# A change to a kernel

A Trainium2 kernel in raw Bass. Each change is traced through the code before it is run; then its result is given, and at the end why.

## The inputs

From the reference program:

~~~python
kernel_name = 'mk_decoder_preln_d4_seqx_r8_af9fd2'
~~~

The reference program's inputs, by name, type and shape:

~~~text
x: float32 [4, 256, 128]
ctx_768: float32 [4, 1601, 96]
mask_BxS_bf1: bool [4, 256]
mask_BxS2_bf1: bool [4, 1601]
L0_attn_Wq: float32 [128, 128]
L0_attn_Wk: float32 [128, 128]
L0_attn_Wv: float32 [128, 128]
L0_attn_Wo: float32 [128, 128]
L0_attn_ln_g: float32 [128]
L0_attn_ln_b: float32 [128]
L0_attn_head_scales: float32 [8]
L0_attn_head_dirs: float32 [8, 3]
L0_xattn_Wq: float32 [128, 1024]
L0_xattn_Wk: float32 [96, 1024]
L0_xattn_Wv: float32 [96, 1024]
L0_xattn_Wout: float32 [1024, 128]
L0_xattn_bout: float32 [128]
L0_ffn_w1: float32 [512, 128]
L0_ffn_b1: float32 [512]
L0_ffn_w2: float32 [128, 512]
L0_ffn_b2: float32 [128]
L1_attn_W_qkv: float32 [384, 128]
L1_attn_W_out: float32 [128, 128]
L1_xattn_Wq: float32 [128, 128]
L1_xattn_bq: float32 [128]
L1_xattn_Wk: float32 [96, 128]
L1_xattn_bk: float32 [128]
L1_xattn_Wv: float32 [96, 128]
L1_xattn_bv: float32 [128]
L1_xattn_Wo: float32 [128, 128]
L1_xattn_bo: float32 [128]
L1_ffn_gate_w: float32 [16, 128]
L1_ffn_w1: float32 [16, 128, 512]
L1_ffn_w2: float32 [16, 512, 128]
L2_attn_Wq1: float32 [128, 128]
L2_attn_Wq2: float32 [128, 128]
L2_attn_Wk1: float32 [128, 128]
L2_attn_Wk2: float32 [128, 128]
L2_attn_Wv: float32 [128, 256]
L2_attn_Wc: float32 [256, 128]
L2_attn_lq1: float32 [16, 8]
L2_attn_lk1: float32 [16, 8]
L2_attn_lq2: float32 [16, 8]
L2_attn_lk2: float32 [16, 8]
L2_xattn_Wq: float32 [128, 128]
L2_xattn_Wk: float32 [96, 128]
L2_xattn_Wv: float32 [96, 128]
L2_xattn_W_film_in: float32 [128, 256]
L2_xattn_b_film_in: float32 [256]
L2_xattn_W_film_out: float32 [128, 256]
L2_xattn_b_film_out: float32 [256]
L2_xattn_g_norm_in: float32 [128]
L2_xattn_b_norm_in: float32 [128]
L2_xattn_g_norm_out: float32 [128]
L2_xattn_b_norm_out: float32 [128]
L2_xattn_g_ffn: float32 [128]
L2_xattn_b_ffn: float32 [128]
L2_xattn_W1: float32 [128, 512]
L2_xattn_b1: float32 [512]
L2_xattn_W2: float32 [512, 128]
L2_xattn_b2: float32 [128]
L2_xattn_log_dt: float32 [128]
L2_xattn_A_re: float32 [128, 64]
L2_xattn_A_im: float32 [128, 64]
L2_xattn_C_re: float32 [128, 64]
L2_xattn_C_im: float32 [128, 64]
L2_xattn_D_skip: float32 [128]
L2_xattn_mod_gate: float32 []
L2_ffn_conv_w: float32 [128, 128, 3]
L2_ffn_conv_b: float32 [128]
L2_ffn_wqkv: float32 [384, 128]
L2_ffn_bqkv: float32 [384]
L2_ffn_wo: float32 [128, 128]
L2_ffn_bo: float32 [128]
L2_ffn_ln1_g: float32 [128]
L2_ffn_ln1_b: float32 [128]
L2_ffn_gate_w: float32 [128, 8]
L2_ffn_gate_b: float32 [8]
L2_ffn_w1: float32 [8, 128, 512]
L2_ffn_b1: float32 [8, 512]
L2_ffn_w2: float32 [8, 512, 128]
L2_ffn_b2: float32 [8, 128]
L2_ffn_ln2_g: float32 [128]
L2_ffn_ln2_b: float32 [128]
L3_attn_ln1_w: float32 [128]
L3_attn_ln1_b: float32 [128]
L3_attn_ln2_w: float32 [128]
L3_attn_ln2_b: float32 [128]
L3_attn_modr_w1: float32 [128, 32]
L3_attn_modr_b1: float32 [32]
L3_attn_modr_w2: float32 [32, 1]
L3_attn_modr_b2: float32 [1]
L3_attn_m_in_w: float32 [128, 512]
L3_attn_m_conv_w: float32 [256, 4]
L3_attn_m_conv_b: float32 [256]
L3_attn_m_xproj_w: float32 [256, 33]
L3_attn_m_out_w: float32 [256, 128]
L3_attn_moe_r_w: float32 [128, 8]
L3_attn_moe_r_b: float32 [8]
L3_attn_moe_w1: float32 [8, 128, 512]
L3_attn_moe_b1: float32 [8, 512]
L3_attn_moe_w2: float32 [8, 512, 128]
L3_attn_moe_b2: float32 [8, 128]
L3_xattn_W_d2v: float32 [128, 96]
L3_xattn_b_d2v: float32 [128]
L3_xattn_W_img: float32 [128, 128]
L3_xattn_b_img: float32 [128]
L3_xattn_W_txt: float32 [128, 128]
L3_xattn_b_txt: float32 [128]
L3_xattn_W_att0: float32 [64, 128]
L3_xattn_b_att0: float32 [64]
L3_xattn_W_att1: float32 [64, 128]
L3_xattn_b_att1: float32 [64]
L3_xattn_W_f1: float32 [512, 256]
L3_xattn_b_f1: float32 [512]
L3_xattn_W_f2: float32 [128, 512]
L3_xattn_b_f2: float32 [128]
L3_ffn_ln1_g: float32 [128]
L3_ffn_ln1_b: float32 [128]
L3_ffn_ln2_g: float32 [128]
L3_ffn_ln2_b: float32 [128]
L3_ffn_Wq: float32 [128, 128]
L3_ffn_bq: float32 [128]
L3_ffn_Wk: float32 [128, 128]
L3_ffn_bk: float32 [128]
L3_ffn_Wv: float32 [128, 128]
L3_ffn_bv: float32 [128]
L3_ffn_Wo: float32 [128, 128]
L3_ffn_bo: float32 [128]
L3_ffn_Wr: float32 [128, 8]
L3_ffn_br: float32 [8]
L3_ffn_e_w1: float32 [8, 128, 512]
L3_ffn_e_b1: float32 [8, 512]
L3_ffn_e_w2: float32 [8, 512, 128]
L3_ffn_e_b2: float32 [8, 128]
~~~

## The kernel

This version passes the check below. Parts that the changes do not touch are left out, as marked.

~~~python
from contextlib import ExitStack, contextmanager
import concourse.bass as bass
import numpy as np
from concourse import mybir
F32 = mybir.dt.float32
BF16 = mybir.dt.bfloat16
U8 = mybir.dt.uint8
I32 = mybir.dt.int32
ALU = mybir.AluOpType
ACT = mybir.ActivationFunctionType
X = mybir.AxisListType.X
RADD = bass.bass_isa.ReduceOp.add
RMAX = bass.bass_isa.ReduceOp.max
P = 128
B, S, C = 4, 256, 128
# ... lines 16 to 18 left out
CTX, CD = 1601, 96
JT = (CTX + P - 1) // P
JLAST = CTX - (JT - 1) * P
CHUNKS = [(c, min(512, CTX - c)) for c in range(0, CTX, 512)]
# ... lines 23 to 25 left out
class Core:
    def __init__(self, nc, ctx, dram):
        self.nc, self.ctx, self.dram = nc, ctx, dram
        self.turn = 0
        self.banks = [[ctx.enter_context(nc.semaphore(f"bank{b}_signal{i}")) for i in range(SIGNALS)]
# ... lines 31 to 34 left out
        self.zT = self.sb("z_columns", [P, N])
# ... lines 36 to 48 left out
        self.ps = ctx.enter_context(nc.psum_tensor("banks", [P, 8, 512], F32))
    def sb(self, name, shape, dt=F32, ctx=None):
        return (ctx or self.ctx).enter_context(self.nc.sbuf_tensor(name, shape, dt))
# ... lines 52 to 54 left out
        self.turn = 1 - self.turn
# ... lines 56 to 62 left out
    def loop(self, count):
        with self.nc.Fori(0, count) as i:
            turn = self.turn
# ... lines 66 to 71 left out
        self.engine, self.done, self.n = engine, done, 0
# ... lines 73 to 155 left out
def linear_columns(k, jobs):
    items = [(j, half) for j in jobs for half in range(2)]
    with k.stage() as (block, signal):
        product, by_act, by_dve = signal(), signal(), signal()
        def freed(eng, n):
            m = n - 8
            if m >= 0:
                eng.wait_ge(by_act if m % 2 else by_dve, m // 2 + 1)
# ... lines 164 to 172 left out
        def _(act):
            for n, ((dst, parts, bias, scale, func), half) in enumerate(items):
                if n % 2:
                    act.wait_ge(product, n + 1)
                    act.activation(dst[:, half * 512:(half + 1) * 512], k.ps[0:dst.shape[0], n % 8, :],
                                   func or ACT.Identity, bias=0.0 if bias is None else bias,
                                   scale=scale).then_inc(by_act, 1)
# ... lines 180 to 195 left out
def linear_rows(k, parts, write, width, row=None):
# ... lines 197 to 218 left out
def self_attention(k, ctx_name, qT, kT, v, y, heads, dv, causal=True):
# ... lines 220 to 228 left out
    with ExitStack() as ctx:
# ... lines 230 to 238 left out
        with k.stage() as (block, signal):
            scanned, reduced, turned, shifted, scored, exped, summed, copied, upright, recip, normed = (signal() for _ in range(11))
# ... lines 241 to 254 left out
            def _(pe):
# ... lines 256 to 272 left out
                def score(u):
                    pe.wait_ge(shifted, u + 1)
                    if u:
                        pe.wait_ge(copied, u)
# ... lines 277 to 290 left out
                    mm.then_inc(scored, 1)
                def turn(u):
                    pe.wait_ge(reduced, seen[u])
                    for s in range(len(units[u][2])):
                        mm = pe.transpose(k.ps[:, s, spare], low[:, u % 2, s, :], k.ident[:])
                    mm.then_inc(turned, 1)
# ... lines 297 to 314 left out
                pe.wait_ge(copied, len(units))
# ... lines 316 to 320 left out
            def _(act):
                for u, (b, g, segments) in enumerate(units):
                    act.wait_ge(scored, u + 1)
# ... lines 324 to 328 left out
                    act.copy(yT[:, first:first + n, g, :], k.ps[:, 4:4 + n, spare]).then_inc(copied, 1)
            @block.vector
            def _(dve):
                for u, (b, g, segments) in enumerate(units):
# ... lines 333 to 339 left out
                    if u >= 2:
                        dve.wait_ge(scored, u - 1)
# ... lines 342 to 346 left out
                for t in range(TILES):
# ... lines 348 to 351 left out
                    dve.tensor_tensor(y[:, t], o[:, :, 0:dv], rden[:, t, :, None].broadcast_to([P, heads, dv]), ALU.mult).then_inc(normed, 1)
# ... lines 353 to 369 left out
    return (pad_heads(np.tile(t, (1, 4)).astype(np.float32), d, 1).T for t in (cos, sin))
# ... lines 371 to 375 left out
WEIGHTS = {
    "L0_attn": [
        ("q", P, 2 * P, lambda i: pad_heads(i["L0_attn_Wq"].T, 16, 2)),
        ("q_turned", P, 2 * P, lambda i: pad_heads(turn_halves(i["L0_attn_Wq"].T, 16), 16, 2)),
        ("k", P, 2 * P, lambda i: pad_heads(i["L0_attn_Wk"].T, 16, 2)),
        ("k_turned", P, 2 * P, lambda i: pad_heads(turn_halves(i["L0_attn_Wk"].T, 16), 16, 2)),
        ("v", P, P, lambda i: i["L0_attn_Wv"].T),
        ("o", P, P, lambda i: i["L0_attn_Wo"].T),
# ... lines 384 to 389 left out
    "L2_attn": [
        ("q1", P, 4 * P, lambda i: pad_heads(i["L2_attn_Wq1"], 8, 4)),
# ... lines 392 to 402 left out
ORDER = ["L0_attn", "L0_xattn", "L0_ffn", "L1_attn", "L1_xattn", "L1_ffn",
         "L2_attn", "L2_xattn", "L2_ffn", "L3_attn", "L3_xattn", "L3_ffn"]
def places(table, size):
    at, out = 0, {}
# ... lines 407 to 410 left out
def load_weights(k, layer, ctx):
# ... lines 412 to 415 left out
    with k.stage() as (block, signal):
        here = signal()
        @block.sync
        def _(sp):
            if total:
                sp.dma_start(w[:], k.dram[layer + "_weights"]).then_inc(here, 16)
            if length:
                sp.dma_start(r[:], k.dram[layer + "_rows"].broadcast_to([P, length])).then_inc(here, 16)
            sp.wait_ge(here, 16 * (bool(total) + bool(length)))
    out = {n: w[0:e[1], at:at + e[2]] for n, (at, e) in where.items()}
    out.update({n: r[:, at:at + e[1]] for n, (at, e) in rows.items()})
    return out
def layer0_attention(k):
# ... lines 429 to 434 stand in the diff
        v = k.sb("L0_v", [P, TILES, H, 32], ctx=ctx)
        y = k.sb("L0_y", [P, TILES, H, d], ctx=ctx)
        geo = k.sb("L0_geo", [P, TILES, H, d], ctx=ctx)
        normalise(k, k.x, k.z)
        accumulate(k, k.z)
        normalise(k, k.z, k.z)
# ... lines 441 to 468 left out
def rotate(k, a, turned, w):
    G = a.shape[1]
    with k.stage() as (block, signal):
        own, sined = signal(), signal()
        views = [(g, slice(b * S, (b + 1) * S)) for g in range(G) for b in range(B)]
# ... lines 474 to 496 left out
def value_rows(k, parts, v, heads, d, row=None):
# ... lines 498 to 572 left out
def project_context(k, jobs_T, jobs_rows):
# ... lines 574 to 576 left out
    both = [("T", i) for i in items] + [("rows", r) for r in rows]
    with k.stage() as (block, signal):
        product, by_act, by_dve = signal(), signal(), signal()
        @block.tensor
        def _(pe):
            for n, (kind, item) in enumerate(both):
                if n >= 8:
                    pe.wait_ge(by_act if n % 2 else by_dve, (n - 8) // 2 + 1)
                if kind == "T":
# ... lines 586 to 591 left out
        def take(engine, n):
            kind, item = both[n]
            engine.wait_ge(product, n + 1)
            if kind == "T":
# ... lines 596 to 604 left out
            return write(engine.copy if n % 2 else engine.tensor_copy, j, src.shape[1], o)
        @block.scalar
        def _(act):
            for n in range(1, len(both), 2):
                take(act, n).then_inc(by_act, 1)
# ... lines 610 to 613 left out
WEIGHTS["L0_xattn"] = []
WEIGHTS["L1_xattn"] = [
    ("q", P, P, lambda i: i["L1_xattn_Wq"]),
    ("bq", P, 1, lambda i: col(i["L1_xattn_bq"])),
    ("k", CD, P, lambda i: i["L1_xattn_Wk"]),
    ("bk", P, 1, lambda i: col(i["L1_xattn_bk"])),
    ("v", CD, P, lambda i: i["L1_xattn_Wv"]),
    ("o", P, P, lambda i: i["L1_xattn_Wo"]),
]
ROWS["L0_xattn"] = [("bout", P, "L0_xattn_bout")]
ROWS["L1_xattn"] = [("bv", P, "L1_xattn_bv"), ("bo", P, "L1_xattn_bo")]
ALL = B * CTX
AT = (ALL + P - 1) // P
PARTS = (range(0, 24), range(24, AT))
HALVES = 2
BLOCKS = 8 * HALVES
UNITS = 2 * BLOCKS
# ... lines 631 to 639 stand in the diff
        @block.vector
        def _(dve):
            step = Steps(dve, own)
            for a, high, low in pairs:
                step(dve.tensor_copy(high, a))
                dve.tensor_tensor(low, a, high, ALU.subtract)
def height(j):
    return min(P, ALL - j * P)
def attend_all_places(k, c1, rows1, fold_q, fold_v, bufs):
    ring, top, folded_top, neg, low, spread_top, q1, first_sums, part, y, yT, gap, recip, zeros = bufs
    with k.stage() as (block, signal):
        scored, copied, shifted, exped, summed = (signal() for _ in range(5))
        maxed, half_fold, folded, turned, negated, spread, placed = (signal() for _ in range(7))
        queried, query_placed, lowest, differed, weighed = (signal() for _ in range(5))
# ... lines 654 to 681 stand in the diff
            def spread_out(u):
                pe.wait_ge(negated, u + 1)
                for a in range(4):
                    mm = pe.transpose(k.ps[:, 6, a * P:(a + 1) * P], neg[:, u % 4, a:a + 1].broadcast_to([P, P]), k.ident[:])
                mm.then_inc(spread, 1)
            def values(s):
                u, js = GROUP[s]
                bank = 4 + u % 2
                pe.wait_ge(exped, s + 1)
                if s == FIRST[u]:
                    if u >= 2:
                        pe.wait_ge(combined if u % 2 else evacuated, u // 2)
                    pe.matmul(k.ps[:, bank, 0:4 * CW], zeros[0:1, 0:P], zeros[0:1, 0:4 * CW], start=True, stop=False)
                for i, j in enumerate(js):
                    for a in range(4):
                        mm = pe.matmul(k.ps[:, bank, a * CW:(a + 1) * CW], ring[0:height(j), s % RING, i, a * P:(a + 1) * P],
                                       rows1[0:height(j), j, :], start=False, stop=s == LAST[u] and i == len(js) - 1 and a == 3)
# ... lines 699 to 705 stand in the diff
            def mix(n):
                pe.wait_ge(y_placed, n + 1)
                for a in range(4):
                    mm = pe.matmul(k.ps[:, 7, a * P:(a + 1) * P], yT[:, a * P:(a + 1) * P], fold_v[:, n // 2, :], start=True, stop=True)
                mm.then_inc(mixed, 1)
            query(0)
            for s in range(len(GROUP) + LAG + 3):
# ... lines 713 to 720 stand in the diff
                        mix(u // 2)
                if 0 <= s - LAG - 1 < len(GROUP):
# ... lines 723 to 729 stand in the diff
        def _(act):
            def place(u):
                act.wait_ge(spread, u + 1)
                if u >= 2:
# ... lines 734 to 743 stand in the diff
                full = [j for j in js if height(j) == P]
                ins = act.activation(ring[:, s % RING, 0:len(full), :], ring[:, s % RING, 0:len(full), :], ACT.Exp)
                if len(full) < len(js):
                    r = height(AT - 1)
                    ins = act.activation(ring[0:r, s % RING, len(full), :], ring[0:r, s % RING, len(full), :], ACT.Exp)
                ins.then_inc(exped, 1)
            def take(s):
                js = GROUP[s][1]
                for p in range(2):
                    act.wait_ge(scored, 2 * s + p + 1)
                    if s >= RING:
                        act.wait_ge(summed, s - RING + 1)
                    pair = js[2 * p:2 * p + 2]
                    r = height(pair[-1])
                    act.copy(ring[0:r, s % RING, 2 * p:2 * p + len(pair), :], k.ps[0:r, 2 * p:2 * p + len(pair), :]).then_inc(copied, 1)
            def weigh(n):
                act.wait_ge(differed, n + 1)
                act.activation(gap[:, n % 2], gap[:, n % 2], ACT.Exp).then_inc(weighed, 1)
            def place_rows(n):
                act.wait_ge(y_turned, n + 1)
                if n:
                    act.wait_ge(mixed, n)
                act.copy(yT[:], k.ps[0:CD, 7, :]).then_inc(y_placed, 1)
# ... lines 767 to 773 stand in the diff
                if 0 <= s - LAG < len(GROUP):
                    exponentials(s - LAG)
                if s < len(GROUP):
                    take(s)
# ... lines 778 to 784 stand in the diff
            step = Steps(dve, own)
            made = [0]
            behind = [0, 0]
            def shift(s):
                u, js = GROUP[s]
                dve.wait_ge(placed, u + 1)
                full = [j for j in js if height(j) == P]
                o = ring[:, s % RING, 0:len(full), :]
                ins = dve.tensor_tensor(o, o, spread_top[:, u % 2, None, :].broadcast_to([P, len(full), 512]), ALU.add)
                if len(full) < len(js):
                    r = height(AT - 1)
                    o = ring[0:r, s % RING, len(full), :]
                    ins = dve.tensor_tensor(o, o, spread_top[0:r, u % 2, :], ALU.add)
                ins.then_inc(shifted, 1)
            def maximum(s, p):
                u, js = GROUP[s]
                i = s - FIRST[u]
                pair = js[2 * p:2 * p + 2]
                r, m = height(pair[-1]), len(pair)
                dve.wait_ge(copied, 2 * s + p + 1)
# ... lines 805 to 807 left out
                before = ring[0:r, (s - 1) % RING, 2 * p:2 * p + m, :] if i == 1 else o
                if i > 1:
                    dve.wait_ge(maxed, behind[p])
                dve.tensor_tensor(o, before, ring[0:r, s % RING, 2 * p:2 * p + m, :], ALU.max).then_inc(maxed, 1)
# ... lines 812 to 818 left out
            def greatest(u):
                dve.wait_ge(turned, u + 1)
                dve.tensor_reduce(neg[:, u % 4, :], k.ps[:, 6, :].rearrange("p (a j) -> p a j", a=4), X, ALU.max,
                                  negate=True).then_inc(negated, 1)
# ... lines 823 to 828 left out
            def weight(n, part):
                return gap[:, n % 2, part, :, None].broadcast_to([P, 4, CW])
            def rows(bank):
                return k.ps[:, bank, 0:4 * CW].rearrange("p (a e) -> p a e", a=4)
            def evacuate(n):
                dve.wait_ge(summed, LAST[2 * n] + 1)
                dve.tensor_copy(first_sums[:], rows(4)).then_inc(evacuated, 1)
            def combine(n):
                dve.wait_ge(summed, LAST[2 * n + 1] + 1)
# ... lines 838 to 841 left out
                step.start(dve.tensor_tensor(part[:], first_sums[:], weight(n, 0), ALU.mult))
                step(dve.tensor_tensor(y[:], rows(5), weight(n, 1), ALU.mult))
                step(dve.tensor_tensor(y[:], y[:], part[:], ALU.add))
                step(dve.reciprocal(recip[:], y[:, :, CD]))
                dve.tensor_tensor(y[:, :, 0:CD], y[:, :, 0:CD], recip[:, :, None].broadcast_to([P, 4, CD]), ALU.mult).then_inc(combined, 1)
            def add(n):
                dve.wait_ge(mixed, n + 1)
                xs = k.x[:, 4 * (n % 2):4 * (n % 2) + 4, :].rearrange("p a c -> p (a c)")
                if n >= 2:
                    dve.wait_ge(added, n - 1)
# ... lines 852 to 857 stand in the diff
                        add(u // 2)
                if 0 <= s - LAG < len(GROUP):
                    shift(s - LAG)
# ... lines 861 to 881 stand in the diff
                pe.matmul(k.ps[:, h % 4, 0:CD], heads[:, h, 0, :], heads[:, h, 1, 0:CD], start=True, stop=True).then_inc(product, 1)
                if h >= 4:
                    pe.wait_ge(by_dve, h - 3)
                pe.matmul(k.ps[0:CD, 4 + h % 4, 0:P], heads[:, h, 2, 0:CD], heads[:, h, 3, :], start=True, stop=True).then_inc(product, 1)
        @block.scalar
# ... lines 887 to 893 stand in the diff
                dve.wait_ge(product, 2 * h + 2)
                dve.tensor_copy(fold_v[:, h, :], k.ps[0:CD, 4 + h % 4, 0:P]).then_inc(by_dve, 1)
# ... lines 896 to 925 stand in the diff
        to_columns(k, k.z, k.zT)
        with k.stage() as (block, signal):
# ... lines 928 to 937 stand in the diff
        def _(dve):
            for t in tiles:
                dve.memset(t[:], 0.0)
def split_rows(k, name, jobs, start=0, n=N, beside=None):
    items = [(w, src, bias, scale, parts, c, min(512, n - c)) for w, src, bias, scale, parts in jobs for c in range(0, n, 512)]
    with ExitStack() as ctx:
        whole = k.sb(name + "_whole", [P, 2, 512], ctx=ctx)
        rest = k.sb(name + "_rest", [P, 2, 512], ctx=ctx)
        with k.stage() as (block, signal):
# ... lines 947 to 950 left out
            def _(pe):
                for n, (w, src, _, _, _, c, m) in enumerate(items):
# ... lines 953 to 956 left out
            def _(act):
                def rounded(n):
                    _, _, _, _, parts, c, m = items[n]
                    act.wait_ge(rested, n + 1)
                    act.copy(parts[:, 1, c:c + m], rest[:, n % 2, 0:m]).then_inc(middle, 1)
                for n, (w, src, bias, scale, parts, c, m) in enumerate(items):
# ... lines 963 to 967 left out
                    act.copy(parts[:, 0, c:c + m], whole[:, n % 2, 0:m]).then_inc(high, 1)
# ... lines 969 to 972 left out
            def _(dve):
# ... lines 974 to 977 left out
                for n, (w, src, bias, scale, parts, c, m) in enumerate(items):
# ... lines 979 to 985 left out
def spread_queries(k, parts, queries):
    d = 8
    with k.stage() as (block, signal):
        there, placed = signal(), signal()
        @block.sync
        def _(sp):
# ... lines 992 to 995 left out
            for c, (part, _) in enumerate(PART_PAIRS):
                for r in range(2):
                    at = 16 * c + 8 * r
                    sp.dma_start(own[at:at + d, r], rows[r, part]).then_inc(placed, 16)
            sp.wait_ge(placed, 32 * len(PART_PAIRS))
PART_PAIRS = [(0, 0), (0, 1), (1, 0), (1, 1), (0, 2), (2, 0)]
def clipped_attention(k, b, keys, parts, queries, pick, v, y, nans, bufs):
    H, d, K, LAST = 16, 8, 96, 99
    probs, mx, cols, nm, floor, rden, marks, limit, sums = bufs
# ... lines 1005 to 1007 left out
    here = bass.ds(b * S, S)
    with k.stage() as (block, signal):
        arrived = [signal() for _ in range(H // 2)]
        scanned, reduced, own, shifted, turned, placed, spread, floored = (signal() for _ in range(8))
        scored, exped, clipped, summed, kept = (signal() for _ in range(5))
        upright, normed = signal(), signal()
        @block.sync
        def _(sp):
            for p in range(H // 2):
                for c, (_, part) in enumerate(PART_PAIRS):
                    sp.dma_start(keys[16 * c:16 * c + 16, p, :], parts[16 * p:16 * p + 16, part, :]).then_inc(arrived[p], 16)
# ... lines 1019 to 1021 left out
        def _(pe):
            def scan(h, i):
                if i >= 2:
                    pe.wait_ge(reduced, SCANS * h + i - 1)
                elif h:
                    pe.wait_ge(floored if i else placed, h)
# ... lines 1028 to 1031 left out
            def turn(h):
                pe.wait_ge(shifted, h + 1)
                for it in range(TPB):
                    mm = pe.matmul(k.ps[0:LAST, 4, it * P:(it + 1) * P], cols[:, it, :], k.identb[:], start=True, stop=True)
                mm.then_inc(turned, 1)
            def spread_out(h):
                pe.wait_ge(placed, h + 1)
                pe.matmul(k.ps[:, 5, 0:S], pick[:], queries[:, h, here], start=True, stop=True).then_inc(spread, 1)
            def score(h, g):
# ... lines 1041 to 1047 left out
                mm.then_inc(scored, 1)
# ... lines 1049 to 1088 left out
        def _(act):
# ... lines 1090 to 1095 left out
            for h in range(H):
                for g, js in enumerate(GROUPS1):
                    n = len(GROUPS1) * h + g
                    act.wait_ge(scored, n + 1)
# ... lines 1100 to 1108 left out
        def _(dve):
# ... lines 1110 to 1125 left out
            def place(h):
                dve.wait_ge(turned, h + 1)
                dve.tensor_copy(queries[K:LAST, h, here], k.ps[K:LAST, 4, 0:S]).then_inc(placed, 1)
            def clip(h, g):
# ... lines 1130 to 1133 left out
                js = GROUPS1[g]
# ... lines 1135 to 1169 left out
def layer1_context(k):
    H, d = 16, 8
    LAST = 99
    with ExitStack() as ctx:
# ... lines 1174 to 1194 left out
        bufs = (k.sb("L1x_probs", [P, 2, 4, S], ctx=ctx), k.sb("L1x_maxima", [P, 8], ctx=ctx), cols,
# ... lines 1196 to 1198 left out
        with k.stage() as (block, signal):
            here, own, rows = signal(), signal(), signal()
            @block.sync
            def _(sp):
                sp.dma_start(c_all[:], k.dram["context"].rearrange("b c n -> c b n")).then_inc(here, 16)
                sp.wait_ge(here, 16)
            @block.vector
            def _(dve):
                step = Steps(dve, own)
                dve.tensor_reduce(three[:], k.ident[:, 96:LAST], X, ALU.add).then_inc(rows, 1)
# ... lines 1209 to 1214 left out
                dve.wait_ge(here, 16)
# ... lines 1216 to 1381 left out
def layer1_attention(k):
    H, d, G = 16, 8, 4
    with ExitStack() as ctx:
# ... lines 1385 to 1424 left out
        with k.loop(B) as b:
# ... lines 1426 to 1434 left out
            with k.stage() as (block, signal):
                scored, taken, summed, own, normed = (signal() for _ in range(5))
                @block.tensor
                def _(pe):
                    def score(u):
                        if u >= 2:
                            pe.wait_ge(taken, u - 1)
                        for i in range(2):
                            h = 2 * u + i
                            bank = 2 * (u % 2) + i
                            pe.matmul(k.ps[:, bank, 0:S], kb[:, h // 4, h % 4, 0:P], qb[:, h // 4, :], start=True, stop=True)
                            mm = pe.matmul(k.ps[:, bank, S:S + P], kb[:, h // 4, h % 4, P:S], qb[:, h // 4, P:S], start=True, stop=True)
                        mm.then_inc(scored, 1)
# ... lines 1448 to 1464 left out
                def _(dve):
# ... lines 1466 to 1476 left out
                    for u in range(pairs):
                        dve.wait_ge(scored, u + 1)
# ... lines 1479 to 1503 left out
def experts(k, name, E, xT, gates, acc, b1, func):
    with ExitStack() as ctx:
# ... lines 1506 to 1508 left out
        def load(block, here, slot, e):
            @block.sync
            def _(sp):
                sp.dma_start(w[:, slot].rearrange("p a f d -> p (a f d)"), source[bass.ds(e, 1), :, :].rearrange("o p n -> (o p) n")).then_inc(here, 16)
                sp.wait_ge(here, 16)
# ... lines 1514 to 1827 left out
        before = k.sb("L3a_before", [P, TPB, S], ctx=ctx)
        strict = k.sb("L3a_strictly_before", [P, P], ctx=ctx)
        rank, chosen, at, weight = (k.sb("L3a_" + n, [P, TILES], ctx=ctx) for n in ("rank", "chosen", "position", "weight"))
# ... lines 1831 to 1833 left out
        sp = k.sb("L3a_sp", [P, TILES, 33], ctx=ctx)
# ... lines 1835 to 2009 left out
def best_places(k, w, ct, c_all, hidden):
    H = 4
    with ExitStack() as ctx:
# ... lines 2013 to 2030 left out
        with k.loop(B) as b:
# ... lines 2032 to 2043 left out
            with k.stage() as (block, signal):
                scored, copied, topped, exped, left, weighed, taken, recip, turned, moved, summed, stored = (signal() for _ in range(12))
                @block.tensor
                def _(pe):
# ... lines 2048 to 2070 left out
                    for u, (it, h) in enumerate(units):
                        if u:
                            pe.wait_ge(copied, u)
# ... lines 2074 to 2076 left out
                        mm.then_inc(scored, 1)
# ... lines 2078 to 2081 left out
                def _(act):
                    def copy(u):
                        act.wait_ge(scored, u + 1)
                        if u >= 2:
                            act.wait_ge(topped, u - 1)
                            act.wait_ge(exped, u - 1)
                        act.copy(sc[:, u % 2, :], k.ps[:, 0:4, :].rearrange("p a n -> p (a n)")[:, 0:CTX]).then_inc(copied, 1)
                    def move(it):
                        for i in range(4):
# ... lines 2091 to 2095 left out
                            act.copy(pT[0:r, i % 2, 0:c], k.ps[0:r, 4 + i % 2, 0:c]).then_inc(moved, 1)
# ... lines 2097 to 2132 left out
                def _(dve):
# ... lines 2134 to 2142 left out
                    for u in range(len(units)):
                        dve.wait_ge(copied, u + 1)
# ... lines 2145 to 2190 left out
def filter_spectrum(k, w, spectrum, c_all, seen, hidden):
    full = [P, P, LOW]
    with ExitStack() as ctx:
# ... lines 2194 to 2200 left out
        with k.stage() as (block, signal):
            here, masks, powers, own = (signal() for _ in range(4))
            sines, sined, exps, exped = (signal() for _ in range(4))
            @block.sync
            def _(sp):
                sp.dma_start(tables[:], k.dram["L2s_tables"]).then_inc(here, 16)
                sp.dma_start(seen[:], k.dram["context_mask"]).then_inc(masks, 16)
                sp.dma_start(c_all[:], k.dram["context"].rearrange("b c n -> c b n")).then_inc(here, 16)
                sp.wait_ge(here, 32)
# ... lines 2210 to 2290 left out
        with k.stage() as (block, signal):
            product, copied, spectral = signal(), signal(), signal()
            @block.tensor
            def _(pe):
# ... lines 2295 to 2298 left out
                pe.wait_ge(copied, 4)
# ... lines 2300 to 2306 left out
            def _(dve):
                for i in range(4):
                    dve.wait_ge(product, i + 1)
                    dve.tensor_copy(kt[:, 32 * i:32 * i + 32, :].rearrange("p d a -> p (d a)"), k.ps[0:LOW, i, :]).then_inc(copied, 1)
# ... lines 2311 to 2313 left out
def layer2_context(k):
    with ExitStack() as ctx:
# ... lines 2316 to 2326 left out
        with k.stage() as (block, signal):
            here = signal()
            @block.sync
            def _(sp):
                sp.dma_start(mask[:], k.dram["text_mask"]).then_inc(here, 16)
                sp.wait_ge(here, 16)
            @block.vector
            def _(dve):
                dve.wait_ge(here, 16)
# ... lines 2336 to 2466 left out
def scaled_columns(k, weight, src, dst, scale, bias):
    n = src.shape[1]
    chunks = [(c, min(512, n - c)) for c in range(0, n, 512)]
    with k.stage() as (block, signal):
        product, by_act, by_dve = signal(), signal(), signal()
        @block.tensor
        def _(pe):
            for i, (c, m) in enumerate(chunks):
                if i >= 8:
                    pe.wait_ge(by_act if i % 2 else by_dve, (i - 8) // 2 + 1)
                pe.matmul(k.ps[:, i % 8, 0:m], weight, src[:, c:c + m], start=True, stop=True).then_inc(product, 1)
        @block.scalar
        def _(act):
            for i, (c, m) in enumerate(chunks):
                if i % 2:
                    act.wait_ge(product, i + 1)
                    act.activation(dst[:, c:c + m], k.ps[:, i % 8, 0:m], ACT.Identity, bias=bias, scale=scale).then_inc(by_act, 1)
# ... lines 2484 to 2489 left out
def attend_image(k, b, q1, k1, v1, fused, bufs):
    d = 64
    probs, mx, shift, sums, rden, tmp = bufs
    groups = [range(j, min(j + 4, JT)) for j in range(0, JT, 4)]
    scans = [(it, c, n) for it in range(TPB) for c, n in CHUNKS]
    with k.stage() as (block, signal):
        scanned, reduced, own, shifted, turned, placed = (signal() for _ in range(6))
        scored, exped, summed, kept, upright = (signal() for _ in range(5))
        @block.tensor
        def _(pe):
            def score(g):
# ... lines 2501 to 2506 left out
                mm.then_inc(scored, 1)
# ... lines 2508 to 2513 left out
            for n, (it, c, m) in enumerate(scans):
                if n >= 2:
                    pe.wait_ge(reduced, n - 1)
                pe.matmul(k.ps[:, 4 + n % 2, 0:m], q1[:, it * P:(it + 1) * P], k1[:, c:c + m], start=True, stop=True).then_inc(scanned, 1)
# ... lines 2518 to 2521 left out
            pe.wait_ge(placed, 1)
# ... lines 2523 to 2531 left out
        def _(act):
            act.wait_ge(turned, 1)
            act.copy(q1[d:d + 1, :], k.ps[d:d + 1, 7, 0:S]).then_inc(placed, 1)
            for g, js in enumerate(groups):
                act.wait_ge(scored, g + 1)
# ... lines 2537 to 2542 left out
            act.copy(sums[:], k.ps[0:d + 1, 6, 0:S]).then_inc(kept, 1)
# ... lines 2544 to 2558 left out
def layer3_context(k):
    with ExitStack() as ctx:
# ... lines 2561 to 2569 left out
        with ExitStack() as inner:
            big = k.sb("L3x_big", [P, B * CTX], ctx=inner)
            ints = k.sb("L3x_integers", [P, B * CTX], BF16, ctx=inner)
            with ExitStack() as first:
                vis = k.sb("L3x_visual", [P, B * CTX], ctx=first)
                with k.stage() as (block, signal):
                    here = signal()
                    @block.sync
                    def _(sp):
                        sp.dma_start(big[0:CD, :].rearrange("c (b n) -> c b n", b=B), k.dram["context"].rearrange("b c n -> c b n")).then_inc(here, 16)
                        sp.wait_ge(here, 16)
# ... lines 2581 to 2599 left out
            q1 = k.sb("L3x_q_batch", [P, S], ctx=inner)
            k1 = k.sb("L3x_k", [P, CTX], ctx=inner)
            v1 = k.sb("L3x_v", [P, JT, 65], ctx=inner)
            bufs = (k.sb("L3x_probs", [P, 2, 4, S], ctx=inner), k.sb("L3x_maxima", [P, 2 * len(CHUNKS)], ctx=inner),
# ... lines 2604 to 2624 left out
            for i in range(2):
                to_columns(k, fused, k.zT)
                with k.loop(B) as b:
                    with k.stage() as (block, signal):
                        product, taken, seen, copied = (signal() for _ in range(4))
                        both = joint[:, 2 + i:3 + i]
                        @block.tensor
                        def _(pe):
                            pe.matmul(k.ps[:, 0, 0:S], halves[:], k.zT[:, bass.ds(b * S, S)], start=True, stop=True).then_inc(product, 1)
                            pe.wait_ge(copied, 1)
# ... lines 2635 to 2643 left out
                        def _(act):
                            act.wait_ge(product, 1)
                            act.mul(q1[:], k.ps[:, 0, 0:S], P ** -0.5)
                            for n, (c, m) in enumerate(CHUNKS):
# ... lines 2648 to 2651 left out
                        def _(dve):
                            dve.tensor_copy(qb[:], ints[:, bass.ds(b * CTX, CTX)]).then_inc(copied, 1)
# ... lines 2654 to 2659 left out
                    attend_image(k, b, q1, k1, v1, fused, bufs)
        with ExitStack() as inner:
# ... lines 2662 to 2684 left out
BUILD = {
    "L0_attn": layer0_attention, "L0_xattn": layer0_context, "L1_xattn": layer1_context,
    "L0_ffn": layer0_ffn, "L1_attn": layer1_attention, "L1_ffn": layer1_ffn,
    "L2_attn": layer2_attention, "L2_ffn": layer2_ffn, "L3_attn": layer3_attention, "L3_ffn": layer3_ffn,
    "L2_xattn": layer2_context, "L3_xattn": layer3_context,
}
def streamed(inputs):
    heads = np.zeros((8, P, 4, P), np.float32)
    wq, wk, wv = (inputs[n].reshape(-1, 8, P) for n in ("L0_xattn_Wq", "L0_xattn_Wk", "L0_xattn_Wv"))
    heads[:, :, 0] = wq.transpose(1, 2, 0)
# ... lines 2695 to 2706 stand in the diff
            "L3a_experts": expert_blocks(inputs["L3_attn_moe_w1"], inputs["L3_attn_moe_w2"]),
            "L3f_experts": expert_blocks(inputs["L3_ffn_e_w1"], inputs["L3_ffn_e_w2"])}
def dram_inputs(inputs):
    arrays = {"x": inputs["x"].reshape(TILES, P, C).transpose(1, 0, 2)}
    for layer in ORDER:
        table = WEIGHTS.get(layer)
        if table:
            _, total = places(table, 2)
            block = np.zeros((P, total), np.float32)
            at = 0
            for name, rows, columns, lay in table:
                block[0:rows, at:at + columns] = lay(inputs)
                at += columns
            arrays[layer + "_weights"] = block
        if layer in ROWS:
            arrays[layer + "_rows"] = np.concatenate([inputs[i].reshape(1, -1) for _, _, i in ROWS[layer]], 1)
    arrays.update(streamed(inputs))
    return {n: np.ascontiguousarray(a) for n, a in arrays.items()}
def build_program(nc, dram, out, layers):
    with ExitStack() as ctx:
        k = Core(nc, ctx, dram)
        make_constants(k)
        mark_rows(k)
        with k.stage() as (block, signal):
            here = signal()
            @block.sync
            def _(sp):
# ... lines 2734 to 2741 stand in the diff
            stored = signal()
            @block.sync
            def _(sp):
                sp.dma_start(out, k.x[:]).then_inc(stored, 16)
                sp.wait_ge(stored, 16)
def kernel(**inputs):
    import concourse.bacc as bacc
    from concourse.bass_utils import run_bass_kernel_spmd
    arrays = dram_inputs({n: np.asarray(a) for n, a in inputs.items()})
    nc = bacc.Bacc("TRN2", target_bir_lowering=False, num_devices=1)
    dram = {n: nc.dram_tensor("in_" + n, a.shape, mybir.dt.from_np(a.dtype), kind="ExternalInput").ap()
            for n, a in arrays.items()}
    out = nc.dram_tensor("out_x", (P, TILES, C), F32, kind="ExternalOutput").ap()
    build_program(nc, dram, out, ORDER)
    result = run_bass_kernel_spmd(nc, [{"in_" + n: a for n, a in arrays.items()}], core_ids=[0]).results[0]["out_x"]
    return np.ascontiguousarray(result.transpose(1, 0, 2)).reshape(B, S, C)
~~~

## The check

Each version is built for the chip and then run in the instruction-level simulator with its race detector on. The run must end, and the outputs must be finite and agree with the reference within bounds. A version can fail by a data race, a semaphore race, a deadlock, NaN or inf, wrong values, a read of memory that it has not written, or a refusal by the build. The simulator fills memory that was never written with NaN and refuses most reads of bytes that still belong to an earlier tile. The race detector takes semaphore waits and drains, with what follows from them, as order. Queue order serves between TensorE's matmuls and transposes, except in the row-tile case below; on another engine it does not order a compute instruction's write after an earlier compute instruction's read, whatever the distance. It also counts as data races, when nothing orders them, two engines on one PSUM bank and 32-partition quadrant, reads included; two matmuls from different row tiles of one tiling mode into one bank and quadrant; and two Pool instructions in which different Q7 cores both read or both write the same 16 partitions, the cores being counted from each operand's start partition. A wait on an engine's compute instruction covers its earlier compute instructions. Most reads of SBUF or PSUM bytes last written under another tensor's name are refused, padding included.

## Change 1, to the kernel above

~~~diff
--- before.py
+++ after.py
@@ -429,6 +429,8 @@
     H, d, G = 8, 16, 2
     with ExitStack() as ctx:
         w = load_weights(k, "L0_attn", ctx)
+        if k.context_ahead:
+            k.context_ahead.begin(k)
         raw = [k.sb(f"L0_raw{i}", [P, G, N], ctx=ctx) for i in range(4)]
         q, qt, kk, kt = raw
         direct = [k.sb(f"L0_direct{i}", [P, G, N], ctx=ctx) for i in range(2)]
@@ -631,9 +633,11 @@
 GROUP = [(u, PARTS[u % 2][c:c + 4]) for u in range(UNITS) for c in range(0, len(PARTS[u % 2]), 4)]
 FIRST = [min(s for s, g in enumerate(GROUP) if g[0] == u) for u in range(UNITS)]
 LAST = [max(s for s, g in enumerate(GROUP) if g[0] == u) for u in range(UNITS)]
-LAG = 8
-RING = 10
+LAG = 9
+RING = 11
 CW = CD + 1
+QUERY_AFTER = [sum(LAST[u] + 3 < FIRST[2 * n - 2] + 5 for u in range(UNITS)) for n in range(BLOCKS)]
+TURN_AFTER = [1 + sum(FIRST[2 * n] + 5 <= LAST[u] + 1 for n in range(BLOCKS - 1)) for u in range(UNITS)]
 def split_in_two(k, pairs):
     with k.stage() as (block, signal):
         own = signal()
@@ -654,28 +658,39 @@
         evacuated, own, combined, y_turned, y_placed, mixed, added = (signal() for _ in range(7))
         @block.tensor
         def _(pe):
+            def thrice(n, part):
+                return fold_q[:, n // 2, part, :]
             def query(n):
                 if n >= 3:
                     pe.wait_ge(added, n - 2)
                 if n:
-                    pe.wait_ge(query_placed, n)
-                pe.matmul(k.ps[0:CD, 7, :], fold_q[:, n // 2, :], k.zT[:, (n % 2) * 512:(n % 2 + 1) * 512],
+                    pe.wait_ge(query_placed, 3 * n)
+                if n > 1:
+                    pe.wait_ge(placed, QUERY_AFTER[n])
+                for part, bank in enumerate((7, 6)):
+                    pe.matmul(k.ps[:, bank, :], thrice(n, part), k.zT[:, (n % 2) * 512:(n % 2 + 1) * 512],
+                              start=True, stop=True).then_inc(queried, 1)
+                pe.wait_ge(query_placed, 3 * n + 1)
+                pe.matmul(k.ps[:, 7, :], thrice(n, 2), k.zT[:, (n % 2) * 512:(n % 2 + 1) * 512],
                           start=True, stop=True).then_inc(queried, 1)
             def score(s):
                 u, js = GROUP[s]
                 if s == FIRST[u] and u % 2 == 0:
-                    pe.wait_ge(query_placed, u // 2 + 1)
-                for p in range(2):
-                    if s:
-                        pe.wait_ge(copied, 2 * s - 1 + p)
-                    for i, j in enumerate(js[2 * p:2 * p + 2]):
-                        mm = pe.matmul(k.ps[0:height(j), 2 * p + i, :], c1[:, j * P:j * P + height(j)], q1[:, u // 2 % 2, :],
-                                       start=True, stop=True)
-                    mm.then_inc(scored, 1)
+                    pe.wait_ge(query_placed, 3 * (u // 2 + 1))
+                if s:
+                    pe.wait_ge(copied, 2 * s)
+                for part in range(3):
+                    for i, j in enumerate(js):
+                        r = 32 * ((i + part) % 4)
+                        mm = pe.matmul(k.ps[0:height(j), i, :], c1[r:r + 32, j * P:j * P + height(j)], q1[r:r + 32, u // 2 % 2, part, :],
+                                       start=part == 0, stop=part == 2)
+                        if part == 2 and (i == 1 or i == len(js) - 1):
+                            mm.then_inc(scored, 1)
             def turn(u):
                 pe.wait_ge(folded, u + 1)
                 if u:
                     pe.wait_ge(placed, u)
+                pe.wait_ge(query_placed, 3 * TURN_AFTER[u])
                 for a in range(4):
                     mm = pe.transpose(k.ps[:, 6, a * P:(a + 1) * P], folded_top[:, a * P:(a + 1) * P], k.ident[:])
                 mm.then_inc(turned, 1)
@@ -699,7 +714,7 @@
                 mm.then_inc(summed, 1)
             def turn_rows(n):
                 pe.wait_ge(combined, n + 1)
-                pe.wait_ge(query_placed, min(n + 3, BLOCKS))
+                pe.wait_ge(query_placed, 3 * min(n + 3, BLOCKS))
                 for a in range(4):
                     mm = pe.transpose(k.ps[0:CD, 7, a * P:(a + 1) * P], y[:, a, 0:CD], k.ident[:])
                 mm.then_inc(y_turned, 1)
@@ -713,8 +728,8 @@
                 if s < len(GROUP):
                     score(s)
                 for u in range(UNITS):
-                    if s == LAST[u] + 1:
-                        turn(u)
+                    if s == LAST[u] + 2:
+                        spread_out(u)
                     if s == FIRST[u] + 5 and u % 2 == 0 and u + 2 < UNITS:
                         query(u // 2 + 1)
                     if s == LAST[u] + LAG + 3 and u % 2:
@@ -723,7 +738,7 @@
                     values(s - LAG - 1)
                 for u in range(UNITS):
                     if s == LAST[u] + 1:
-                        spread_out(u)
+                        turn(u)
                     if s == LAST[u] + LAG + 2 and u % 2:
                         turn_rows(u // 2)
         @block.scalar
@@ -734,10 +749,11 @@
                     act.wait_ge(shifted, LAST[u - 2] + 1)
                 act.copy(spread_top[:, u % 2, :], k.ps[:, 6, :]).then_inc(placed, 1)
             def query(n):
-                act.wait_ge(queried, n + 1)
                 if n >= 2:
                     act.wait_ge(scored, 2 * LAST[2 * n - 3] + 2)
-                act.copy(q1[:, n % 2, :], k.ps[0:CD, 7, :]).then_inc(query_placed, 1)
+                for part, bank in enumerate((7, 6, 7)):
+                    act.wait_ge(queried, 3 * n + part + 1)
+                    act.copy(q1[:, n % 2, part, :], k.ps[:, bank, :]).then_inc(query_placed, 1)
             def exponentials(s):
                 js = GROUP[s][1]
                 act.wait_ge(shifted, s + 1)
@@ -767,7 +783,7 @@
             query(0)
             for s in range(len(GROUP) + LAG + 3):
                 for u in range(UNITS):
-                    if s == LAST[u] + 2:
+                    if s == LAST[u] + 3:
                         place(u)
                     if s == LAST[u] + LAG + 3 and u % 2:
                         place_rows(u // 2)
@@ -778,7 +794,7 @@
                 for u in range(UNITS):
                     if s == FIRST[u] + 5 and u % 2 == 0 and u + 2 < UNITS:
                         query(u // 2 + 1)
-                    if s == LAST[u] + 3 and u % 2:
+                    if s == LAST[u] + 4 and u % 2:
                         weigh(u // 2)
         @block.vector
         def _(dve):
@@ -852,6 +868,8 @@
                 dve.tensor_tensor(xs, xs, k.ps[:, 7, :], ALU.add).then_inc(added, 1)
             for s in range(len(GROUP) + LAG + 3):
                 for u in range(UNITS):
+                    if s == LAST[u] + 2:
+                        greatest(u)
                     if s == LAST[u] + LAG + 2:
                         (combine if u % 2 else evacuate)(u // 2)
                     if s == LAST[u] + LAG + 4 and u % 2:
@@ -861,21 +879,21 @@
                 if s < len(GROUP):
                     maximum(s, 0)
                 for u in range(UNITS):
-                    if s == LAST[u] + 1:
-                        greatest(u)
-                    if s == LAST[u] + 2 and u % 2:
+                    if s == LAST[u] + 3 and u % 2:
                         differ(u // 2)
                 if s < len(GROUP):
                     maximum(s, 1)
                     if s == LAST[GROUP[s][0]]:
                         fold(GROUP[s][0])
             add(BLOCKS - 1)
-def fold_weights(k, heads, fold_q, fold_v):
+def fold_weights(k, a):
     H = 8
+    heads, fold_q, fold_v = a.heads, a.fold_q, a.fold_v
     with k.stage() as (block, signal):
         product, by_act, by_dve = signal(), signal(), signal()
         @block.tensor
         def _(pe):
+            pe.wait_ge(a.here, 48)
             for h in range(H):
                 if h >= 4:
                     pe.wait_ge(by_act, h - 3)
@@ -887,7 +905,9 @@
         def _(act):
             for h in range(H):
                 act.wait_ge(product, 2 * h + 1)
-                act.mul(fold_q[:, h, :], k.ps[:, h % 4, 0:CD], 1.5 * P ** -0.5).then_inc(by_act, 1)
+                act.mul(fold_q[:, h].rearrange("p t (r d) -> p t r d", r=4),
+                        k.ps[:, h % 4, 0:CD].rearrange("p (t d) -> p t d", t=3)[:, :, None, :].broadcast_to([P, 3, 4, 32]),
+                        1.5 * P ** -0.5).then_inc(by_act, 1)
         @block.vector
         def _(dve):
             for h in range(H):
@@ -896,30 +916,38 @@
 class ContextAhead:
     def __init__(self, k, ctx):
         self.here = ctx.enter_context(k.nc.semaphore("context_loaded"))
-        self.c1 = k.sb("L0x_context", [CD, ALL], ctx=ctx)
+        self.c1 = k.sb("L0x_context", [P, ALL], ctx=ctx)
         self.rows1 = k.sb("L0x_context_rows", [P, AT, CW], ctx=ctx)
-        self.heads = k.sb("L0x_all_weights", [P, 8, 4, P], ctx=ctx)
+        self.fold_q = k.sb("L0x_folded_q", [P, 8, 3, P], ctx=ctx)
+        self.fold_v = k.sb("L0x_folded_v", [CD, 8, P], ctx=ctx)
+        self.unfolded = ExitStack()
+        self.heads = k.sb("L0x_all_weights", [P, 8, 4, P], ctx=self.unfolded)
         with k.stage() as (block, signal):
             @block.gpsimd
             def _(pool):
                 pool.memset(self.rows1[:], 1.0)
+        self.begun = False
+    def begin(self, k):
+        self.begun = True
         with k.stage() as (block, signal):
             @block.sync
             def _(sp):
                 sp.dma_start(self.heads[:], k.dram["L0x_heads"]).then_inc(self.here, 16)
-                sp.dma_start(self.c1[:].rearrange("c (b n) -> c b n", b=B), k.dram["context"].rearrange("b c n -> c b n")).then_inc(self.here, 16)
+                sp.dma_start(self.c1[:], k.dram["context_thirds"]).then_inc(self.here, 16)
                 sp.dma_start(self.rows1[:, :, 0:CD], k.dram["context_rows"]).then_inc(self.here, 16)
 def layer0_context(k):
     with k.ahead, ExitStack() as ctx:
+        a = k.context_ahead
+        if not a.begun:
+            a.begin(k)
+        with a.unfolded:
+            fold_weights(k, a)
         w = load_weights(k, "L0_xattn", ctx)
-        a = k.context_ahead
-        fold_q = k.sb("L0x_folded_q", [P, 8, CD], ctx=ctx)
-        fold_v = k.sb("L0x_folded_v", [CD, 8, P], ctx=ctx)
         zeros = k.sb("L0x_zeros", [P, 512], BF16, ctx=ctx)
         bufs = (k.sb("L0x_ring", [P, RING, 4, 512], ctx=ctx), k.sb("L0x_maxima", [P, 2, 2, 512], ctx=ctx),
                 k.sb("L0x_folded_maxima", [P, 512], ctx=ctx), k.sb("L0x_minus_max", [P, 4, 4], ctx=ctx),
                 k.sb("L0x_lowest", [P, 4], ctx=ctx), k.sb("L0x_spread", [P, 2, 512], ctx=ctx),
-                k.sb("L0x_q_context", [CD, 2, 512], ctx=ctx), k.sb("L0x_first_sums", [P, 4, CW], ctx=ctx),
+                k.sb("L0x_q_context", [P, 2, 3, 512], ctx=ctx), k.sb("L0x_first_sums", [P, 4, CW], ctx=ctx),
                 k.sb("L0x_weighted", [P, 4, CW], ctx=ctx), k.sb("L0x_y", [P, 4, CW], ctx=ctx), k.sb("L0x_y_columns", [CD, 512], ctx=ctx),
                 k.sb("L0x_gap", [P, 2, 2, 4], ctx=ctx), k.sb("L0x_reciprocal", [P, 4], ctx=ctx), zeros)
         normalise(k, k.x, k.z)
@@ -928,10 +956,8 @@
             @block.vector
             def _(dve):
                 dve.memset(zeros[:], 0.0)
-                dve.wait_ge(a.here, 48)
                 dve.tensor_tensor(k.x[:], k.x[:], w["bout"][:, None, :].broadcast_to([P, TILES, P]), ALU.add)
-        fold_weights(k, a.heads, fold_q, fold_v)
-        attend_all_places(k, a.c1, a.rows1, fold_q, fold_v, bufs)
+        attend_all_places(k, a.c1, a.rows1, a.fold_q, a.fold_v, bufs)
 def clear(k, *tiles):
     with k.stage() as (block, signal):
         @block.vector
@@ -2695,12 +2721,18 @@
     heads[:, :, 1, :CD] = wk.transpose(1, 2, 0)
     heads[:, :, 2, :CD] = wv.transpose(1, 2, 0)
     heads[:, :, 3] = inputs["L0_xattn_Wout"].reshape(8, P, P)
+    columns = inputs["ctx_768"].reshape(ALL, CD).T
+    thirds = np.zeros((4, 32, ALL), np.float32)
+    for i in range(4):
+        for part in range(3):
+            for j in range(i, AT, 4):
+                thirds[(i + part) % 4, :, j * P:j * P + height(j)] = columns[32 * part:32 * part + 32, j * P:j * P + height(j)]
     rows = np.zeros((AT * P, CD), np.float32)
     rows[:ALL] = inputs["ctx_768"].reshape(ALL, CD)
     tables = np.concatenate([by_low_time(0), by_low_time(1)], 1)
     return {"L2s_tables": tables, "context_mask": inputs["mask_BxS2_bf1"].view(np.uint8).reshape(1, B * CTX),
             "text_mask": inputs["mask_BxS_bf1"].view(np.uint8).reshape(TILES, P).T,
-            "context": inputs["ctx_768"].transpose(0, 2, 1), "L0x_heads": heads.transpose(1, 0, 2, 3),
+            "context": inputs["ctx_768"].transpose(0, 2, 1), "context_thirds": thirds.reshape(P, ALL), "L0x_heads": heads.transpose(1, 0, 2, 3),
             "context_rows": rows.reshape(AT, P, CD).transpose(1, 0, 2),
             "L1f_experts": expert_blocks(inputs["L1_ffn_w1"], inputs["L1_ffn_w2"]),
             "L2f_experts": expert_blocks(inputs["L2_ffn_w1"], inputs["L2_ffn_w2"]),
@@ -2734,8 +2766,7 @@
                 sp.dma_start(k.x[:], dram["x"]).then_inc(here, 16)
                 sp.wait_ge(here, 16)
         k.ahead = ExitStack()
-        if "L0_xattn" in layers:
-            k.context_ahead = ContextAhead(k, k.ahead)
+        k.context_ahead = ContextAhead(k, k.ahead) if "L0_xattn" in layers else None
         for layer in layers:
             BUILD[layer](k)
         with k.stage() as (block, signal):
~~~

### Trace

1. The diff, in order.
- `layer0_attention`: `k.context_ahead.begin(k)` starts three loads after the weights.
- Constants: `LAG` 8→9, `RING` 10→11, new `QUERY_AFTER` and `TURN_AFTER`.
- PE `query`: three matmuls through banks 7, 6, 7; `query_placed` and `queried` now count 3 per query.
- PE `score`: one wait on `copied`, then three partial products per bank 0..3, from 32-row slices of `c1` and `q1`.
- PE `turn`: new wait. `turn_rows`: threshold times 3. `turn` and `spread_out` change places.
- ACT `query`: three copies. `place` and `weigh` run one trip later. DVE `greatest` and `differ` also run one trip later.
- `fold_weights`: waits `here` 48 on PE and writes `fold_q` as [P, 8, 3, P] with four-fold repetition.
- `ContextAhead`: `c1` has 128 partitions, the folded weights move here, `heads` is in its own stack, and `begin` is separate.
- `layer0_context`, `streamed` and `build_program` follow suit.

2. Constants. PARTS have 24 and 27 tiles (ALL = 6404, AT = 51, last height 4), so units take 6 and 7 groups. FIRST = 0, 6, 13, 19, 26 and LAST = 5, 12, 18, 25. `QUERY_AFTER[2]` counts LAST+3 < 18: u=0 (8) and u=1 (15), giving 2. `TURN_AFTER[0]` = 1 + (5<=6) = 2. `TURN_AFTER[2]` counts 5 and 18 against 19, giving 3.

3. Can the bank 6 or 7 handshake of `query` deadlock? For n=0, PE raises `queried` to 1 and 2, and ACT copies on 1, giving `query_placed` 1. PE's `wait_ge(query_placed, 3*n + 1)` passes, the third matmul gives `queried` 3, and ACT ends at 3. For n=2, at trip 18, PE needs `placed` 2; ACT did `place(1)` at trip 15. ACT also waits `scored` for LAST[1], issued at trip 12. The last query, n=15, is issued at FIRST[28]+5 on both engines. `turn(2)` at trip 19 needs `query_placed` 9, which query 2 of trip 18 supplies. No cycle.

4. Can bank 6 be overwritten between `turn`, `greatest`, `spread_out` and `place`? `turn(0)` is at the end of trip 6, after query 1 (trip 5), and waits `query_placed` 6. `greatest(0)` is at trip 7, `spread_out(0)` at trip 7 behind `negated`, and `place(0)` at trip 8. `turn(1)` waits `placed` 1. Query 2 at trip 18 waits `placed` 2, and `turn(2)` comes at 19 with its wait of 9. The bank passes through one owner at a time.

5. Does the later `place` meet `shift`? For odd u, FIRST+LAG = FIRST+9 and LAST+3 = FIRST+9. DVE waits `placed`; ACT runs `place` at the head of that trip, before its `exponentials`. PE's `spread_out` was a trip earlier and depends on DVE's `greatest`, also a trip earlier. It resolves.

6. Ring reuse: `take(s)` waits `summed` s-RING+1 = s-10, so `values(s-11)` is done. PE issues that at trip s-1, since `values(s-LAG-1)` is `values(s-10)` at trip s. Slot s%11 last held group s-11, exactly the one waited for. `score(s)` waits `copied` 2s, all of group s-1, which covers all four banks.

7. `score` run by hand for s=1, four tiles. The lines are `r = 32 * ((i + part) % 4)` and `k.ps[0:height(j), i, :]`, with `start=part == 0`.
- Part 0: bank 0 from rows 0:32, bank 1 from 32:64, bank 2 from 64:96, bank 3 from 96:128.
- Part 1: bank 0 from rows 32:64, bank 1 from 64:96, bank 2 from 96:128, bank 3 from 0:32.
- Part 2: bank 0 from rows 64:96, bank 1 from 96:128, bank 2 from 0:32, bank 3 from 32:64.
The data layout agrees: `thirds[(i + part) % 4]` holds columns 32*part.. for tiles j ≡ i mod 4, and `js` starts at a multiple of 4 (24 also), so i = j % 4. The repeated `fold_q` gives q1 third `part` on all four 32-row groups. Values are therefore right if accumulation is ordered.

8. Is accumulation ordered? Bank 0 quadrants 0..3 are written by row tile 0 in part 0 and by row tile 32 in part 1. Between them in the queue stand only three matmuls from tiles 32, 64 and 96. No `wait_ge` lies inside the `for part` loop; the only increments are on part 2. The Trainium skill (PSUM page) says that two TensorE writes from different row tiles of one tiling mode into one bank × quadrant collide, with error 1004 or silently wrong sums, and that software must synchronise them. The check does not let queue order serve between two such writes.

9. Could something else order the two? Part 1 into bank 0 shares row tile 32 with part 0 into bank 1, so it follows that one, not the tile-0 matmul. All operands have 32 contraction rows with 512 moving columns and full output heights, so the tiling mode is the same. The single wait `copied` 2s precedes all parts. Nothing orders them, and this already holds in `score(0)`. The last group of each odd unit, with i = 0..2, has the same shape: bank 0 from tiles 0, 32 and 64.

10. Space in layer0_context, per partition: c1 25616, rows1 19788, fold_q 12288, fold_v 4096, zeros 1024, ring 90112, maxima 8192, folded 2048, spread 4096, q1 12288, three CW buffers 4656, y columns 2048, small ones 160, bout 512: 186924 bytes. x, z and zT add 12288, giving 199212 against about 212992. The remaining constants are left out; what is visible fits.

11. Loads. `begin` runs before `fold_weights`, which waits `here` 48 (three DMAs of 16). The memset of `rows1` is in an earlier stage. Only PE waits for `here`, and ACT and DVE go through `product`. `heads` is released after the fold stage. The `fold_q` write has shape [P,3,4,32] on both sides, from a 96-column PSUM read. `c1` is filled on all 128 partitions from `thirds`, its unused blocks zero.

12. Forecast. The handshakes, slots and layout close. The row-tile rotation in `score` leaves writes into one bank from different row tiles with no semaphore between them, on every schedule from the first group. The race detector should report that first.

Verdict before the run: it fails with a data race (chance of passing: 6 in 100).

### Result

The version failed with a data race.

~~~text
PsumBankConflict: PSUM bank conflict (core 0): PE WRITE(banks) and the earlier PE WRITE(banks) both use PSUM bank 0, partitions 0-31, and nothing orders them: the earlier instruction is PE instruction #852 and engine PE is only synchronized with PE instructions through #851. PSUM collision: two Tensor Engine matmuls from different row tiles (stationary operands at SBUF partitions 0 and 32, tiling mode 32x128) write the same PSUM bank quadrant (partitions 0-127 and 0-127) without ordering. The PE array runs different row tiles of one tiling mode concurrently; on trn2 this is NRT error 1004 (PSUM_COLLISION) at 4 or more fp32 columns per matmul and silently wrong sums at 1-2 columns.
Prior Instruction I-2235 :  PE Matmult wait:S[bank0_signal13]>=3 out=[dt.float32@banks_set:[[4096, 128], [1, 512]]] in=[dt.float32@L0x_q_context_set:[[3072, 32], [1, 512]], dt.float32@L0x_context_set:[[6404, 32], [1, 128]]] start_tensor_calc=True stop_tensor_calc=False tile_size=(32, 128) tile_position=(0, 0) 
Current Instruction I-2239 :  PE Matmult out=[dt.float32@banks_set:[[4096, 128], [1, 512]]] in=[dt.float32@L0x_q_context_set+98816:[[3072, 32], [1, 512]], dt.float32@L0x_context_set+204928:[[6404, 32], [1, 128]]] start_tensor_calc=False stop_tensor_calc=False tile_size=(32, 128) tile_position=(32, 0) 
~~~

## Trying a fix

Steps 8 and 9 found it: #852 is part 0 of bank 0 at row tile 0, and I-2239 is part 1 at row tile 32. A repair must keep a bank's three parts in one row tile; the four-fold `q1` already allows that, so only the `c1` layout changes.

~~~diff
--- before.py
+++ after.py
@@ -682,6 +682,6 @@
                 for part in range(3):
                     for i, j in enumerate(js):
-                        r = 32 * ((i + part) % 4)
-                        mm = pe.matmul(k.ps[0:height(j), i, :], c1[r:r + 32, j * P:j * P + height(j)], q1[r:r + 32, u // 2 % 2, part, :],
+                        r, at = 32 * i, j // 4 * P
+                        mm = pe.matmul(k.ps[0:height(j), i, :], c1[r:r + 32, part, at:at + height(j)], q1[r:r + 32, u // 2 % 2, part, :],
                                        start=part == 0, stop=part == 2)
                         if part == 2 and (i == 1 or i == len(js) - 1):
@@ -917,5 +917,5 @@
     def __init__(self, k, ctx):
         self.here = ctx.enter_context(k.nc.semaphore("context_loaded"))
-        self.c1 = k.sb("L0x_context", [P, ALL], ctx=ctx)
+        self.c1 = k.sb("L0x_context", [P, 3, (AT + 3) // 4 * P], ctx=ctx)
         self.rows1 = k.sb("L0x_context_rows", [P, AT, CW], ctx=ctx)
         self.fold_q = k.sb("L0x_folded_q", [P, 8, 3, P], ctx=ctx)
@@ -2723,9 +2723,10 @@
     heads[:, :, 3] = inputs["L0_xattn_Wout"].reshape(8, P, P)
     columns = inputs["ctx_768"].reshape(ALL, CD).T
-    thirds = np.zeros((4, 32, ALL), np.float32)
+    thirds = np.zeros((4, 32, 3, (AT + 3) // 4 * P), np.float32)
     for i in range(4):
         for part in range(3):
             for j in range(i, AT, 4):
-                thirds[(i + part) % 4, :, j * P:j * P + height(j)] = columns[32 * part:32 * part + 32, j * P:j * P + height(j)]
+                at = j // 4 * P
+                thirds[i, :, part, at:at + height(j)] = columns[32 * part:32 * part + 32, j * P:j * P + height(j)]
     rows = np.zeros((AT * P, CD), np.float32)
     rows[:ALL] = inputs["ctx_768"].reshape(ALL, CD)
@@ -2733,5 +2734,5 @@
     return {"L2s_tables": tables, "context_mask": inputs["mask_BxS2_bf1"].view(np.uint8).reshape(1, B * CTX),
             "text_mask": inputs["mask_BxS_bf1"].view(np.uint8).reshape(TILES, P).T,
-            "context": inputs["ctx_768"].transpose(0, 2, 1), "context_thirds": thirds.reshape(P, ALL), "L0x_heads": heads.transpose(1, 0, 2, 3),
+            "context": inputs["ctx_768"].transpose(0, 2, 1), "context_thirds": thirds.reshape(P, 3, (AT + 3) // 4 * P), "L0x_heads": heads.transpose(1, 0, 2, 3),
             "context_rows": rows.reshape(AT, P, CD).transpose(1, 0, 2),
             "L1f_experts": expert_blocks(inputs["L1_ffn_w1"], inputs["L1_ffn_w2"]),
~~~

Bank i now takes all its partial products from row tile 32 * i, where queue order serves; other row tiles write other banks. Each group starts at a multiple of four, so i equals j % 4 and the layout agrees. `c1` needs 3 * 13 * 128 floats, 19968 bytes per partition instead of 25616. No semaphore count changes. The remaining risk is a fault in the later handshakes or in left-out lines that the first group hid. Chance of passing: 86 in 100.

The patched version passed the check.

The pass confirms that the conflict is gone and that the later handshakes hold in the simulator; the patched version was not run on a chip. It cures the fault, adds no wait and gives up only the rotation of row tiles. "A repair must keep a bank's three parts in one row tile" is too strong: a semaphore between parts would also order them. Beside the `c1` layout, `r` changes too.

## Why change 1 failed

The rule that decides is stated by the check: queue order does not serve between two matmuls from different row tiles of one tiling mode on one bank and quadrant. The Trainium skill's PSUM page agrees. Before the change each bank took one 96-row matmul per tile, so no second row tile met it. The hazard is real on a chip too: where two such writes of 512 columns overlap in time, the page gives error 1004. The failed version was not run on one.

The trace in hindsight. Step 8 decided it, with the rotation listed in step 7. Step 9 has one false phrase, "full output heights": tile 50 has `height(j)` of 4, so its matmuls write 4 partitions. The blamed pair is unaffected. The patched version keeps the handshakes of steps 3 to 6 unchanged, and its pass settles those doubts for the simulator only. Step 10 left the remaining constants uncounted, as their lines are left out.

To carry over. When matmuls use only some of the array's rows, for instance because a contraction is split into pieces that accumulate in PSUM, list the row tile of every matmul per bank and quadrant. Either keep them in one row tile or order two different ones of one tiling mode by a semaphore wait or a drain, because queue order does not count there.
